# Overlapping the expert router and the last attention block's finish with the first two expert blocks: new PSUM banks for the transposed combine weights, a stepped `route_b`, and moved waits in all three engine streams

A Trainium2 kernel in raw Bass, reviewed for correctness before it was run.

## The reference

~~~python
import numpy as np
import jax
import jax.numpy as jnp
def _softmax(x, axis=-1):
    return jax.nn.softmax(x, axis=axis)
def _gelu(x):
    return jax.nn.gelu(x, approximate=True)
def _silu(x):
    return jax.nn.silu(x)
def _sigmoid(x):
    return jax.nn.sigmoid(x)
def _layernorm(x, axis=-1, eps=1e-05):
    m = jnp.mean(x, axis=axis, keepdims=True)
    v = jnp.var(x, axis=axis, keepdims=True)
    return (x - m) / jnp.sqrt(v + eps)
def _scatter_add(tgt, idx, src, axis=0):
    return tgt.at[idx].add(src)
def _segment_sum(src, seg, n):
    return jax.ops.segment_sum(src, seg, n)
kernel_name = 'mk_adj_ffn_d1_adj_r2_2ec9cd'
def setup_inputs(seed: int=0):
    np.random.seed(seed)
    _w = jnp.asarray
    def _rec_inputs():
        import jax
        import jax.numpy as jnp
        _gk = jax.random.key(seed)
        x = -0.0005207 + 1.001 * jax.random.normal(jax.random.fold_in(_gk, 1), (4096, 128), jnp.float32)
        _w = (1.0 + jnp.arange(4096, dtype=jnp.float32)) ** (-0.5)
        _w = _w / _w.mean()
        _pij = jnp.clip(0.000976562 * _w[:, None] * _w[None, :], 0.0, 1.0)
        _a = jax.random.uniform(jax.random.fold_in(_gk, 2), (4096, 4096)) < _pij
        adj = _a.astype(jnp.int32)
        return (x, adj)
    x, adj = _rec_inputs()
    def _L0_gnn_setup():
        import jax, jax.numpy as jnp
        import numpy as np
        N, D, H = (4096, 128, 128)
        NEG_BIG = -1000000000.0
        LEAKY_SLOPE = 0.01
        key = jax.random.key(seed)
        ks = jax.random.split(key, 6)
        inlayer = jax.random.normal(ks[0], (N, D), jnp.float32)
        inlayer2 = jax.random.normal(ks[1], (N, D), jnp.float32)
        adj_mat = jax.random.randint(ks[2], (N, N), 0, 2, jnp.int32)
        W = jax.random.uniform(ks[3], (H, D), jnp.float32, -1.0, 1.0) * np.float32(np.sqrt(6.0 / (D + H)))
        b = jnp.zeros((H,), jnp.float32)
        w1 = jax.random.uniform(ks[4], (H,), jnp.float32, -1.0, 1.0) * np.float32(np.sqrt(6.0 / (H + 1)))
        b1 = jnp.zeros((1,), jnp.float32)
        w2 = jax.random.uniform(ks[5], (H,), jnp.float32, -1.0, 1.0) * np.float32(np.sqrt(6.0 / (H + 1)))
        b2 = jnp.zeros((1,), jnp.float32)
        return {'inlayer': inlayer, 'inlayer2': inlayer2, 'adj_mat': adj_mat, 'W': W, 'b': b, 'w1': w1, 'b1': b1, 'w2': w2, 'b2': b2}
    _L0_gnn_all = _L0_gnn_setup()
    _L0_gnn_in = {k: v for k, v in _L0_gnn_all.items() if k in ('inlayer2', 'W', 'b', 'w1', 'b1', 'w2', 'b2')}
    del _L0_gnn_all
    def _L0_ffn_setup():
        import jax, jax.numpy as jnp
        import numpy as np
        B, T, D, H, E = (16, 2048, 128, 256, 8)
        key = jax.random.key(seed)
        ks = jax.random.split(key, 5)
        x = jax.random.normal(ks[0], (B, T, D), dtype=jnp.float32)
        gate_w = jax.random.normal(ks[1], (D, E), dtype=jnp.float32) * 0.02
        gate_b = jnp.zeros((E,), dtype=jnp.float32)
        W1 = jax.random.normal(ks[2], (E, D, H), dtype=jnp.float32) * 0.02
        b1 = jnp.zeros((E, H), dtype=jnp.float32)
        W2 = jax.random.normal(ks[3], (E, H, D), dtype=jnp.float32) * 0.02
        b2 = jnp.zeros((E, D), dtype=jnp.float32)
        return {'x': x, 'gate_w': gate_w, 'gate_b': gate_b, 'W1': W1, 'b1': b1, 'W2': W2, 'b2': b2}
    _L0_ffn_all = _L0_ffn_setup()
    _L0_ffn_in = {k: v for k, v in _L0_ffn_all.items() if k in ('gate_w', 'gate_b', 'W1', 'b1', 'W2', 'b2')}
    del _L0_ffn_all
    return {'x': x, 'adj': adj, 'L0_gnn_inlayer2': _L0_gnn_in['inlayer2'], 'L0_gnn_W': _L0_gnn_in['W'], 'L0_gnn_b': _L0_gnn_in['b'], 'L0_gnn_w1': _L0_gnn_in['w1'], 'L0_gnn_b1': _L0_gnn_in['b1'], 'L0_gnn_w2': _L0_gnn_in['w2'], 'L0_gnn_b2': _L0_gnn_in['b2'], 'L0_ffn_gate_w': _L0_ffn_in['gate_w'], 'L0_ffn_gate_b': _L0_ffn_in['gate_b'], 'L0_ffn_W1': _L0_ffn_in['W1'], 'L0_ffn_b1': _L0_ffn_in['b1'], 'L0_ffn_W2': _L0_ffn_in['W2'], 'L0_ffn_b2': _L0_ffn_in['b2']}
def reference(x, adj, L0_gnn_inlayer2, L0_gnn_W, L0_gnn_b, L0_gnn_w1, L0_gnn_b1, L0_gnn_w2, L0_gnn_b2, L0_ffn_gate_w, L0_ffn_gate_b, L0_ffn_W1, L0_ffn_b1, L0_ffn_W2, L0_ffn_b2):
    import jax
    import jax.numpy as jnp
    def _L0_gnn_ref(inlayer, inlayer2, adj_mat, W, b, w1, b1, w2, b2):
        import jax, jax.numpy as jnp
        import numpy as np
        N, D, H = (4096, 128, 128)
        NEG_BIG = -1000000000.0
        LEAKY_SLOPE = 0.01
        h = inlayer2 @ W.T + b
        f1 = h @ w1 + b1
        f2 = h @ w2 + b2
        logits = f1[:, None] + f2[None, :]
        bias_mat = NEG_BIG * (1.0 - (adj_mat > 0).astype(jnp.float32))
        coefs = jax.nn.softmax(jax.nn.leaky_relu(logits, LEAKY_SLOPE) + bias_mat, axis=-1)
        vals = coefs @ inlayer
        return vals
    def _L0_ffn_ref(x, gate_w, gate_b, W1, b1, W2, b2):
        import jax, jax.numpy as jnp
        import numpy as np
        B, T, D, H, E = (16, 2048, 128, 256, 8)
        Bb, Tt, Dd = x.shape
        Ee = gate_w.shape[1]
        xf = x.reshape(-1, Dd)
        N = xf.shape[0]
        logits = xf @ gate_w + gate_b
        probs = jax.nn.softmax(logits, axis=-1)
        top2_vals, top2_idx = jax.lax.top_k(probs, 2)
        cw = jnp.zeros((N, Ee), dtype=xf.dtype).at[jnp.arange(N)[:, None], top2_idx].add(top2_vals)
        def step(acc, params):
            w1, bb1, w2, bb2, we = params
            h = jax.nn.gelu(xf @ w1 + bb1, approximate=False)
            y = h @ w2 + bb2
            return (acc + we[:, None] * y, None)
        out, _ = jax.lax.scan(step, jnp.zeros_like(xf), (W1, b1, W2, b2, cw.T))
        return out.reshape(Bb, Tt, Dd)
    x = x + _L0_gnn_ref(_layernorm(x, axis=-1), L0_gnn_inlayer2, adj, L0_gnn_W, L0_gnn_b, L0_gnn_w1, L0_gnn_b1, L0_gnn_w2, L0_gnn_b2)
    x = x + _L0_ffn_ref(_layernorm(x, axis=-1)[None], L0_ffn_gate_w, L0_ffn_gate_b, L0_ffn_W1, L0_ffn_b1, L0_ffn_W2, L0_ffn_b2)[0]
    return x
_drawn_inputs = setup_inputs
def setup_inputs(seed=0):
    import zlib
    import numpy as np
    out = dict(_drawn_inputs(seed))
    spreads = {'L0_gnn_b': (0.0, 0.1),
     'L0_ffn_gate_b': (0.0, 0.585),
     'L0_ffn_b1': (0.0, 0.8),
     'L0_ffn_b2': (0.0, 0.436)}
    factors = {'L0_ffn_gate_w': 3.314, 'L0_ffn_W1': 7.767, 'L0_ffn_W2': 7.089}
    for name, (base, spread) in spreads.items():
        noise = np.random.default_rng([zlib.crc32(name.encode()), seed]).standard_normal(out[name].shape)
        drawn = base * np.exp(spread * noise) if base else spread * noise
        out[name] = jnp.asarray(drawn.astype(out[name].dtype))
    for name, factor in factors.items():
        out[name] = (out[name] * factor).astype(out[name].dtype)
    return out
~~~

## The kernel before

This version passed the check below.

Parts that the change does not touch are left out, as marked.

~~~python
from contextlib import ExitStack
import concourse.bass as bass
from concourse import mybir
P = 128
ALU = mybir.AluOpType
ACT = mybir.ActivationFunctionType
F32 = mybir.dt.float32
F16 = mybir.dt.float16
U8 = mybir.dt.uint8
U32 = mybir.dt.uint32
I32 = mybir.dt.int32
AX_X = mybir.AxisListType.X
RMAX = bass.bass_isa.ReduceOp.max
SLOPE = 0.01
STEEP = 1.0 - SLOPE
LN_EPS = 1e-5
X_SCALE = 1024.0
W_SCALE = 256.0
C_SCALE = 64.0
def gnn_moe_kernel(nc, x, adj, in2, gnn_w, gnn_b, gnn_w1, gnn_b1, gnn_w2, gnn_b2,
                   gate_w, gate_b, W1, b1, W2, b2, out):
    N, D = x.shape
    E, _, H = W1.shape
    NK = N // P
    ST = 512
    NS = N // ST
    TS = ST // P
    Q = 4
    QJ = N // Q
    NB = QJ // P
    PR = 64
    NP = ST // PR
    PS_ = PR // 32
    SLOTS = 4
    CR = 4
    FC = H // P
    LAG = 3
    assert D == P and NS % 2 == 0 and E % 4 == 0 and FC == 2 and NP == 2 * SLOTS
    with ExitStack() as ctx:
        def sb(name, shape, dt=F32):
            return ctx.enter_context(nc.sbuf_tensor(name, shape, dt))
        def sem(name):
            return ctx.enter_context(nc.semaphore(name))
        bank = ctx.enter_context(nc.psum_tensor("bank", [P, 8, 512], F32))
# ... lines 45 to 48 left out
        Y = sb("Y", [P, NK, D])
# ... lines 50 to 122 left out
        HR = 4
# ... lines 124 to 139 left out
        G = c[:, 3, 0:2 * D].rearrange("p (v d) -> p v d", v=2)
# ... lines 141 to 205 left out
        cwt_ready = sem("cwt_ready")
        cwt_copied = sem("cwt_copied")
        h_ready = sem("h_ready")
        gelu_done = sem("gelu_done")
        web_ready = sem("web_ready")
        hw_done = sem("hw_done")
        hh_done = sem("hh_done")
        hl_done = sem("hl_done")
# ... lines 214 to 216 left out
        out_added = sem("out_added")
        out_free = sem("out_free")
        def need(eng, s, v):
            if not (isinstance(v, int) and v <= 0):
                eng.wait_ge(s, v)
        def by_chunk(t):
            return t.rearrange("(q b a e) d -> q a b e d", q=Q, b=NB, a=32, e=4)
        adj_v = adj.rearrange("(t s i) (q j) -> t q i s j", s=PS_, i=32, q=Q)
        out_v = out.rearrange("(n t p) d -> n p t d", t=TS, p=P)
        dst_k = lambda t, q: t[32 * q:32 * q + 32].rearrange("a (b e) d -> a b (e d)", e=4)
        sums = bank[:, 5:8:2, :].rearrange("p b (t c) -> p b t c", c=256)
        ROWS = (1, 2, 5, 6, 7, 0)
        CONV_POOL, CONV_DVE = (2,), (6,)
        AHEAD = 8
        ROUTE = ((0, NK - 2 * TS, 0), (NK - 2 * TS, NK, 1))
        BA = (0, 2, 3)
        block = ctx.enter_context(nc.Block())
        @block.sync
        def _(sp):
            half = NB // 2
            def load_adj(s, p):
                need(sp, conv_done, s * NP + p - SLOTS + 1)
                for q in range(Q):
                    sp.dma_start(stage[32 * q:32 * q + 32, p % SLOTS], adj_v[s * NP + p, q]).then_inc(adj_in[p % SLOTS], 16)
            for b in (0, half):
                for q in range(Q):
                    sp.dma_start(dst_k(in2_j, q)[:, b:b + half],
                                 by_chunk(in2)[q].rearrange("a b e d -> a b (e d)")[:, b:b + half]).then_inc(in2_in[b // half], 16)
            load_adj(0, 0)
            for q in range(Q):
                sp.dma_start(dst_k(x_j, q), by_chunk(x)[q].rearrange("a b e d -> a b (e d)")).then_inc(xj_in, 16)
# ... lines 248 to 259 left out
            sp.dma_start(w1raw, W1.rearrange("e d f -> d e f")).then_inc(w_in, 16)
            sp.dma_start(w2raw, W2.rearrange("e (c f) d -> f (e c) d", c=FC)).then_inc(w_in, 16)
            for p in range(SLOTS, NP):
                load_adj(2, p)
            with sp.Fori(3, NS) as s:
                for p in range(NP):
                    load_adj(s, p)
            with sp.Fori(0, NS) as st:
                sp.wait_ge(out_added, st + 1)
                sp.dma_start(out_v[st], out_sb).then_inc(out_free, 16)
            sp.wait_ge(out_free, 16 * NS + 1)
        @block.gpsimd
        def _(pool):
# ... lines 273 to 292 left out
            for n in range(2):
                pool.wait_ge(in2_in[n], 64)
                part = slice(n * NK // 2, (n + 1) * NK // 2)
                pool.tensor_tensor(prod2[:, part], in2_j[:, part], G[:, 1:2].to_broadcast([P, NK // 2, D]),
                                   ALU.mult).then_inc(prod2_ready, 1)
            pool.wait_ge(pmax_ready, 1)
            pool.partition_all_reduce(all_max[:], part_max[:], P, RMAX).then_inc(amax_ready, 1)
            for p in CONV_POOL:
                pool.wait_ge(adj_in[p % SLOTS], 64 * (p // SLOTS + 1))
                pool.wait_ge(turned, p - 1)
                pool.wait_ge(conv_done, p)
                pool.tensor_scalar(mask[:, p % 2], stage[:, p % SLOTS], 0.0, None, ALU.is_gt).then_inc(conv_done, 1)
            pool.wait_ge(mv1_ready, 1)
            pool.wait_ge(rs1_ready, 1)
# ... lines 307 to 310 left out
            pool.wait_ge(xin_made, 1)
            pool.tensor_tensor(xin, xin, wide(rs1[:]), ALU.mult).then_inc(xin_step, 1)
            pool.wait_ge(xin_step, 1)
            n, steps = NK // 2, 6
            while n:
                pool.tensor_tensor(xin[:, 0:n], xin[:, 0:n], xin[:, n:2 * n], ALU.add).then_inc(pool_step, 1)
                steps += 1
                pool.wait_ge(pool_step, steps)
                n //= 2
            pool.drain().then_inc(xin_sum, 1)
            def split(n, raw, hi, lo):
                pool.wait_ge(w_in, 32)
                pool.tensor_scalar(raw, raw, W_SCALE, None, ALU.mult).then_inc(w_step, 1)
                pool.wait_ge(w_step, 2 * n + 1)
                pool.tensor_copy(hi, raw).then_inc(w_step, 1)
                pool.wait_ge(w_step, 2 * n + 2)
                pool.tensor_tensor(lo, raw, hi, ALU.subtract).then_inc(wsplit, 1)
            def post(s):
# ... lines 329 to 331 left out
                pool.wait_ge(att_ready, s + 1)
                pool.tensor_tensor(xs[:], xn2[:], xown[:], ALU.add).then_inc(xs_ready, 1)
                pool.tensor_tensor(own, xn2[:], xown[:], ALU.add).then_inc(x2_kept, 1)
                pool.drain()
            pool.wait_ge(xn_in, 16)
# ... lines 337 to 343 left out
        def _(act):
# ... lines 345 to 352 left out
            for n, (dst, src) in enumerate(small):
                if len(src.shape) == 3:
                    src = src.rearrange("p a e -> p (a e)")
                act.dma_start(dst, src).then_inc(small_in if n < 4 else late_in, 16)
            def convert(s, p):
                act.wait_ge(adj_in[p % SLOTS], 64 * (s * 2 + p // SLOTS + 1))
# ... lines 359 to 377 left out
            act.wait_ge(b1_ready, 1)
            act.activation(b1T[:], bank[:, 3, 0:E * FC], ACT.Copy).then_inc(b1_copied, 1)
            def post_a(s, par):
                act.wait_ge(c_used, s * NK + NK)
                act.activation(oT[:], bank[:, par, :], ACT.Copy).then_inc(oT_copied, 1)
            def post_b(s):
                act.wait_ge(rinv_ready, s + 1)
                for t in range(TS):
                    ins = act.activation(xn2[:, t], sums[:, t // 2, t % 2, 0:D], ACT.Copy, scale=rinv[:, t:t + 1])
                ins.then_inc(att_ready, 1)
            def post_std(s):
                act.wait_ge(mv2_ready, s + 1)
                act.activation(sd2[:], mv2[:, :, 1], ACT.Sqrt, bias=eps[:]).then_inc(sd2_ready, 1)
            def post_c(s):
                act.wait_ge(x2_kept, s + 1)
                act.wait_ge(nmr_ready, s + 1)
                for t in range(TS):
                    ins = act.activation(xn2[:, t], xs[:, t], ACT.Identity, bias=nmr[:, t:t + 1], scale=rs2[:, t:t + 1])
                ins.then_inc(xn2_ready, 1)
            def post_d(s):
                act.wait_ge(xt_ready, s + 1)
                act.activation(xh[:, bass.ds(s * ST, ST)], bank[:, 5, :], ACT.Copy, scale=X_SCALE).then_inc(xh_ready, 1)
            def route_exp(n0, n1, r):
                act.wait_ge(lgd_ready, r + 1)
                act.activation(pr[:, n0:n1], lg[:, n0:n1], ACT.Exp).then_inc(pr_ready, 1)
            def route_copy(n0, n1, r):
                for n in range(n0, n1, 8):
                    m = min(8, n1 - n)
                    src = bank[0:2 * E, 7 if r else BA[n // 8], 0:m * P // 2].bitcast(F16)
                    act.wait_ge(cwt_ready, n // 8 + 1)
                    act.activation(cwT[:, P * n:P * (n + m)], src, ACT.Copy).then_inc(cwt_copied, 1)
            def supertile(s, par, first=False, last=False):
                for p in range(NP):
                    if first:
# ... lines 412 to 416 left out
                    if p == 0 and not first:
                        post_a(s - 1, 1 - par)
                    if last and p == 0:
                        route_exp(*ROUTE[0])
                    if p == 2 and not first:
                        post_b(s - 1)
                    if p == 3 and not first:
                        post_std(s - 1)
                    if p == 4 and not first:
                        post_c(s - 1)
                    if p == 5 and not first:
                        post_d(s - 1)
            for p in range(5, NP):
                if p not in CONV_DVE:
                    act.wait_ge(conv_done, p)
                    convert(0, p)
            act.wait_ge(y_rows, AHEAD + 1)
            supertile(0, 0, first=True)
            with act.Fori(0, NS // 2 - 1) as i:
                supertile(i * 2 + 1, 1)
                supertile(i * 2 + 2, 0)
            supertile(NS - 1, 1, last=True)
            route_copy(*ROUTE[0])
            post_a(NS - 1, 1)
            def gelu(j, e):
                for f in range(FC):
                    act.wait_ge(h_ready, FC * j + f + 1)
                    if f == 0:
                        need(act, hw_done, j - 1)
                    act.activation(h[:, e % 2, f], bank[:, 2 * ((e + 1) % 2) + f, :], ACT.Gelu,
                                   bias=b1T[:, FC * e + f:FC * e + f + 1],
                                   scale=1.0 / (X_SCALE * W_SCALE)).then_inc(gelu_done, 1)
            def high(j, e):
                act.wait_ge(hw_done, j + 1)
                need(act, ffn2_done, j + 1 - HR)
                act.activation(hh[:, e % HR], hw[:, e % 2], ACT.Copy).then_inc(hh_done, 1)
            def copy_y(st):
                act.wait_ge(ffn2_done, (st + 1) * E)
                act.activation(y_sb, bank[:, 6, :], ACT.Copy, scale=1.0 / (C_SCALE * W_SCALE)).then_inc(y_copied, 1)
            def experts(st, first=False):
                for e in range(E):
                    if e == LAG and not first:
                        copy_y(st - 1)
                    gelu(st * E + e, e)
                    if e or not first:
                        high(st * E + e - 1, (e - 1) % E)
                    if first and e == 1:
                        post_b(NS - 1)
                    if first and e == 2:
                        post_std(NS - 1)
                        post_c(NS - 1)
                    if first and e == 4:
                        post_d(NS - 1)
                    if first and e == 6:
                        route_exp(*ROUTE[1])
            experts(0, first=True)
            route_copy(*ROUTE[1])
            with act.Fori(1, NS) as st:
                experts(st)
            high(NS * E - 1, E - 1)
            copy_y(NS - 1)
        @block.vector
        def _(dve):
            steps = [0, 0]
            def link(ins):
                steps[0] += 1
                ins.then_inc(dve_step, 1)
                dve.wait_ge(dve_step, steps[0])
            dve.memset(ones[:], 1.0)
            dve.memset(sig_bias[:], -500.0)
            link(dve.memset(eps[:], LN_EPS))
            dve.drain().then_inc(dve_const, 1)
            dve.wait_ge(small_in, 64)
            dve.tensor_scalar(w_rep[:, 0], ones[:], w_col[:, 0:1], None, ALU.mult)
            dve.tensor_scalar(w_rep[:, 1], ones[:], w_col[:, 1:2], None, ALU.mult)
            dve.tensor_scalar(b_rep, ones[:], b_col[:], None, ALU.mult).then_inc(brep_done, 1)
            dve.wait_ge(gc_done, 1)
            dve.tensor_copy(G, bank[:, 4, 0:2 * D].rearrange("p (v d) -> p v d", v=2)).then_inc(g_copied, 1)
            dve.wait_ge(g_copied, 1)
            for n in range(2):
                part = slice(n * NK // 2, (n + 1) * NK // 2)
                dve.wait_ge(in2_in[n], 64)
                link(dve.tensor_tensor(prod1[:, part], in2_j[:, part], G[:, 0:1].to_broadcast([P, NK // 2, D]), ALU.mult))
                dve.tensor_reduce(f1_col[:, part], prod1[:, part], AX_X, ALU.add).then_inc(f1_made, 1)
                dve.wait_ge(prod2_ready, n + 1)
                dve.tensor_reduce(f2_col[:, part], prod2[:, part], AX_X, ALU.add).then_inc(f2_made, 1)
            dve.wait_ge(late_in, 16 * 7)
            dve.tensor_tensor(c12[:], bank[:, 4, 2 * D:2 * D + 2], gb12[:], ALU.add)
            dve.wait_ge(f1_made, 2)
            dve.wait_ge(f2_made, 2)
            link(dve.tensor_scalar(nf2[:], f2_col[:], -1.0, None, ALU.mult))
            dve.tensor_reduce(part_max[:, 0:1], f1_col[:], AX_X, ALU.max)
            dve.tensor_reduce(part_max[:, 1:2], f2_col[:], AX_X, ALU.max)
            dve.tensor_reduce(part_max[:, 2:3], nf2[:], AX_X, ALU.max).then_inc(pmax_ready, 1)
            dve.wait_ge(xj_in, 64)
            for k in range(NK // 8):
# ... lines 513 to 523 left out
            dve.scalar_tensor_tensor(bias_r[:], F2, STEEP, tmp[:, 5:6], ALU.mult, ALU.subtract)
            dve.tensor_scalar(bias_u[:], F2, -1.0, None, ALU.mult).then_inc(bias_ready, 1)
            at = maskT[:].rearrange("p r s b i e -> p r s b e i")
            at32v = maskT[:].rearrange("p r s b i e -> p r s (b i e)").bitcast(U32)
# ... lines 528 to 532 left out
            def convert(p):
                dve.wait_ge(adj_in[p % SLOTS], 64 * (p // SLOTS + 1))
                dve.wait_ge(turned, p - 1)
                dve.wait_ge(conv_done, p)
                dve.tensor_scalar(mask[:, p % 2], stage[:, p % SLOTS], 0.0, None, ALU.is_gt).then_inc(conv_done, 1)
            turn(0, 0, 0)
            for k in range(NK // 8, NK):
# ... lines 540 to 545 left out
            for k in range(NK):
                ins = dve.bn_aggr(mv1[:, k], st1[:, k])
            ins.then_inc(mv1_ready, 1)
            dve.wait_ge(ru_exp, 2)
            dve.tensor_copy(Y[:, :, D - 1], u_col[:]).then_inc(y_rows, 1)
# ... lines 551 to 558 left out
            def row_chunk(k):
                dve.tensor_scalar(Y[:, k, 0:D - 1], x_j[:, k, 0:D - 1], mv1[:, k, 0:1], ru[:, k:k + 1],
                                  ALU.subtract, ALU.mult).then_inc(y_rows, 1)
            for k in range(AHEAD):
                row_chunk(k)
# ... lines 564 to 567 left out
            POST = 2
            def post_0(s):
                dve.wait_ge(oT_copied, s + 1)
                dve.tensor_scalar(empty[:], oT[:], 0.0, None, ALU.is_equal).then_inc(empty_ready, 1)
            def post_a(s):
                dve.wait_ge(n_ready, s + 1)
                dve.reciprocal(rinv[:].rearrange("p (b t) -> p b t", b=2), sums[:, :, :, D]).then_inc(rinv_ready, 1)
            def post_b(s, n):
                if n == 0:
                    dve.wait_ge(xs_ready, s + 1)
                    for t in range(TS):
                        ins = dve.bn_stats(st2[:, t], xs[:, t])
                    ins.then_inc(post_step, 1)
                if n == 1:
                    for t in range(TS):
                        ins = dve.bn_aggr(mv2[:, t], st2[:, t])
                    ins.then_inc(mv2_ready, 1)
                if n == 2:
                    dve.wait_ge(sd2_ready, s + 1)
                    dve.reciprocal(rs2[:], sd2[:]).then_inc(post_step, 1)
                if n == 3:
                    dve.scalar_tensor_tensor(nmr[:], mv2[:, :, 0], -1.0, rs2[:], ALU.mult, ALU.mult).then_inc(nmr_ready, 1)
            def post_c(s):
                cols = bass.ds(s * ST, ST)
                dve.wait_ge(xh_ready, s + 1)
                dve.scalar_tensor_tensor(xl[:, cols], bank[:, 5, :], X_SCALE, xh[:, cols], ALU.mult,
                                         ALU.subtract).then_inc(xl_ready, 1)
            def post_d(s):
                dve.wait_ge(lgp_ready, s + 1)
                dve.scalar_tensor_tensor(lg[:, bass.ds(s * TS, TS), :], bank[:, 7, 0:TS * E].rearrange("p (t e) -> p t e", e=E),
                                         1.0 / (X_SCALE * W_SCALE), gateb_sb[:].unsqueeze(1).to_broadcast([P, TS, E]),
                                         ALU.mult, ALU.add).then_inc(lg_kept, 1)
            def route_a(n0, n1, r):
                dve.wait_ge(lg_kept, NS - 2 * (1 - r))
                L = lg[:, n0:n1, :]
                link(dve.tensor_reduce(rowv[:, 0, n0:n1], L, AX_X, ALU.max))
                tt(L, L, rowv[:, 0, n0:n1].unsqueeze(2).to_broadcast([P, n1 - n0, E]), ALU.subtract).then_inc(lgd_ready, 1)
            def route_b(n0, n1, r):
                L, Pr, code_, s1, s2 = (t[:, n0:n1, :] for t in (lg, pr, code, sel1, sel2))
                row = lambda v: rowv[:, v, n0:n1]
                tok = lambda v: row(v).unsqueeze(2).to_broadcast([P, n1 - n0, E])
                dve.wait_ge(pr_ready, r + 1)
                dve.tensor_reduce(row(1), Pr, AX_X, ALU.add)
                link(dve.tensor_reduce(row(2), Pr, AX_X, ALU.max))
                for chosen, t in ((s1, Pr), (s2, L)):
                    link(tt(code_, t, tok(2), ALU.is_equal))
                    link(tt(code_, code_, order[:].unsqueeze(1).to_broadcast([P, n1 - n0, E]), ALU.mult))
                    link(dve.tensor_reduce(row(3), code_, AX_X, ALU.max))
                    link(tt(chosen, code_, tok(3), ALU.is_equal))
                    if chosen is s1:
                        link(dve.scalar_tensor_tensor(L, s1, -2.0, Pr, ALU.mult, ALU.add))
                        link(dve.tensor_reduce(row(2), L, AX_X, ALU.max))
                link(tt(s1, s1, s2, ALU.add))
                dve.reciprocal(row(0), row(1))
                link(tt(Pr, Pr, s1, ALU.mult))
                link(dve.scalar_tensor_tensor(Pr, Pr, C_SCALE, tok(0), ALU.mult, ALU.mult))
                link(dve.tensor_copy(cw16[:, n0:n1, 0:E], Pr))
                tt(cw16[:, n0:n1, E:2 * E], Pr, cw16[:, n0:n1, 0:E], ALU.subtract).then_inc(cw_ready, 1)
            BN = (12, 13, 17, 18)
            def supertile(s, par, first=False, last=False):
                for k in range(NK):
                    if k == 0:
                        dve.wait_ge(turned, (s + 1) * NP)
                    if first and k == 0:
                        dve.wait_ge(grow_ready, NB)
                    need(dve, c_used, s * NK + k - CR + 1)
                    if not first and k in (BN[1], BN[3]):
                        dve.wait_ge(post_step, (s - 1) * POST + (1 if k == BN[1] else 2))
                    dve.scalar_tensor_tensor(
                        c[:, k % CR].rearrange("p (s i) -> p s i", i=32),
                        g_row[:, bass.ds(s * ST, ST)].rearrange("p (s i) -> p s i", i=32), r_col[:, k:k + 1],
                        at[:, par, :, k // 4, k % 4, :], ALU.max, ALU.mult).then_inc(c_ready, 1)
                    if k % 4 == 3 and not last:
                        turn(s + 1, k // 4, 1 - par)
                    if not first and k == 5:
                        post_0(s - 1)
                    if not first and k == 8:
                        post_a(s - 1)
                    if not first and k in BN:
                        post_b(s - 1, BN.index(k))
                    if not first and k == 25:
                        post_c(s - 1)
                    if not first and k == 30:
                        post_d(s - 1)
                    if first and k == 16:
                        dve.wait_ge(late_in, 16 * 7)
                        link(dve.tensor_scalar(gate_h[:], gate_sb[:], W_SCALE, None, ALU.mult))
                        dve.scalar_tensor_tensor(gate_l[:], gate_sb[:], W_SCALE, gate_h[:], ALU.mult,
                                                 ALU.subtract).then_inc(gate_split, 1)
                        link(dve.tensor_scalar(b2h[:], b2_sb[:], W_SCALE, None, ALU.mult))
                        dve.scalar_tensor_tensor(b2l[:], b2_sb[:], W_SCALE, b2h[:], ALU.mult,
                                                 ALU.subtract).then_inc(b2_split, 1)
                    if last and k == 3:
                        route_a(*ROUTE[0])
                    if last and k == 11:
                        route_b(*ROUTE[0])
                    if first and k == NK - 2:
                        dve.wait_ge(S_ready, 1)
                        dve.wait_ge(xn_in, 16)
                        link(dve.tensor_copy(all_rows[:, 0:D], bank[:, 3, 0:D]))
                        link(dve.tensor_scalar(all_rows[:], all_rows[:], ident[:, D - 1:D], None, ALU.mult))
                        link(dve.tensor_copy(all_h[:], all_rows[:]))
                        dve.tensor_tensor(all_l[:], all_rows[:], all_h[:], ALU.subtract).then_inc(all_ready, 1)
            supertile(0, 0, first=True)
            with dve.Fori(0, NS // 2 - 1) as i:
                supertile(i * 2 + 1, 1)
                supertile(i * 2 + 2, 0)
            supertile(NS - 1, 1, last=True)
            def weigh(j, e):
                dve.wait_ge(gelu_done, FC * (j + 1))
                dve.wait_ge(web_ready, j + 1)
                need(dve, hl_done, j - 1)
                dve.tensor_tensor(hw[:, e % 2], h[:, e % 2], bank[:, 4, :].unsqueeze(1).to_broadcast([P, FC, ST]),
                                  ALU.mult).then_inc(hw_done, 1)
            def low(j, e):
                dve.wait_ge(hh_done, j + 1)
                need(dve, ffn2_done, j + 1 - HR)
                dve.tensor_tensor(hl[:, e % HR], hw[:, e % 2], hh[:, e % HR], ALU.subtract).then_inc(hl_done, 1)
            def add_out(st):
                dve.wait_ge(yt_ready, st + 1)
                dve.wait_ge(out_free, st * 16 + 1)
                dve.tensor_tensor(out_sb, bank[:, 5, :].rearrange("p (t d) -> p t d", d=D),
                                  x2[:, bass.ds(st * TS, TS), :], ALU.add).then_inc(out_added, 1)
            def experts(st, first=False):
                for e in range(E):
                    weigh(st * E + e, e)
                    if e or not first:
                        low(st * E + e - 1, (e - 1) % E)
                    if e == LAG + 1 and not first:
                        add_out(st - 1)
                    if first and e == 0:
                        post_0(NS - 1)
                    if first and e == 1:
                        post_a(NS - 1)
                    if first and e == 2:
                        for n in range(4):
                            if n in (1, 3):
                                dve.wait_ge(post_step, (NS - 1) * POST + (n + 1) // 2)
                            post_b(NS - 1, n)
                    if first and e == 4:
                        post_c(NS - 1)
                    if first and e == 5:
                        post_d(NS - 1)
                    if first and e == 6:
                        route_a(*ROUTE[1])
                    if first and e == 7:
                        route_b(*ROUTE[1])
            dve.memset(eps[:], LN_EPS).then_inc(out_free, 1)
            experts(0, first=True)
            with dve.Fori(1, NS) as st:
                experts(st)
            low(NS * E - 1, E - 1)
            add_out(NS - 1)
        @block.tensor
        def _(pe):
            mm = pe.matmul
            pe.wait_ge(brep_done, 1)
            for v in range(2):
                mm(bank[:, 4, D * v:D * v + D], w_rep[:, v], W_sb[:], start=True, stop=True)
            mm(bank[:, 4, 2 * D:2 * D + 2], b_rep, w_col[:], start=True, stop=True).then_inc(gc_done, 1)
            pe.wait_ge(pool_const, 1)
            pe.wait_ge(late_in, 16 * 7)
            pe.transpose(bank[:, 3, 0:E * FC], b1_sb[:], ident[0:E * FC, 0:E * FC]).then_inc(b1_ready, 1)
            for b in range(NB):
                pe.wait_ge(f1_made, 1 if b < NB // 2 else 2)
                need(pe, grow_ready, b - len(ROWS) + 1)
                for e in range(4):
                    k = 4 * b + e
                    ins = mm(bank[:, ROWS[b % len(ROWS)], P * e:P * e + P], f1_col[:, k:k + 1].to_broadcast([P, P]),
                             ident[:], start=True, stop=True)
                ins.then_inc(f1row_ready, 1)
            def post_a(s):
                pe.wait_ge(oT_copied, s + 1)
                for t in range(TS):
                    mm(sums[:, t // 2, t % 2, 0:D + 1], oT[:, P * t:P * t + P], back[:, 0:D + 1], start=True, stop=False)
                    if t == 0:
                        pe.wait_ge(empty_ready, s + 1)
                    mm(sums[:, t // 2, t % 2, 0:D + 1], empty[:, P * t:P * t + P], all_h[:], start=False, stop=False)
                    ins = mm(sums[:, t // 2, t % 2, 0:D + 1], empty[:, P * t:P * t + P], all_l[:], start=False, stop=True)
                ins.then_inc(n_ready, 1)
            def post_b(s):
                pe.wait_ge(xn2_ready, s + 1)
                for t in range(TS):
                    ins = pe.transpose(bank[:, 5, P * t:P * t + P], xn2[:, t], ident[:])
                ins.then_inc(xt_ready, 1)
            def post_c(s):
                pe.wait_ge(xl_ready, s + 1)
                for t in range(TS):
                    toks = bass.ds(s * ST + P * t, P)
                    dst = bank[:, 7, E * t:E * t + E]
                    mm(dst, xh[:, toks], gate_h[:], start=True, stop=False)
                    mm(dst, xl[:, toks], gate_h[:], start=False, stop=False)
                    ins = mm(dst, xh[:, toks], gate_l[:], start=False, stop=True)
                ins.then_inc(lgp_ready, 1)
            def route(n0, n1, r):
                pe.wait_ge(cw_ready, r + 1)
                for n in range(n0, n1, 8):
                    m = min(8, n1 - n)
                    dst = bank[0:2 * E, 7 if r else BA[n // 8], :].bitcast(F16)
                    for t in range(m):
                        ins = pe.transpose(dst[:, P * t:P * t + P], cw16[:, n + t], ident16[:])
                    ins.then_inc(cwt_ready, 1)
            def supertile(s, par, first=False, last=False):
                for k in range(NK):
                    if first:
# ... lines 773 to 775 left out
                    if first and k == NK - 8:
                        pe.wait_ge(xin_sum, 1)
                        pe.wait_ge(gate_split, 1)
                        mm(bank[:, 3, 0:D], ones[:], xin[:, 0], start=True, stop=True).then_inc(S_ready, 1)
                    if not first and k == 4:
                        post_a(s - 1)
                    if not first and k == 19:
                        post_b(s - 1)
                    if not first and k == 24:
                        post_c(s - 1)
                    if last and k == 28:
                        route(*ROUTE[0])
            pe.wait_ge(b1_copied, 1)
            pe.wait_ge(grow_ready, NB)
            supertile(0, 0, first=True)
            pe.wait_ge(all_ready, 1)
            with pe.Fori(0, NS // 2 - 1) as i:
                supertile(i * 2 + 1, 1)
                supertile(i * 2 + 2, 0)
            supertile(NS - 1, 1, last=True)
            pe.wait_ge(cwt_copied, len(BA))
            pe.wait_ge(wsplit, 2)
            pe.wait_ge(b2_split, 1)
            def ffn1(j, e, st):
                cols = bass.ds(st * ST, ST)
                need(pe, gelu_done, FC * (j - 1))
                for f in range(FC):
                    wh, wl = w1h[:, e, P * f:P * f + P], w1l[:, e, P * f:P * f + P]
                    dst = bank[:, 2 * ((e + 1) % 2) + f, :]
                    mm(dst, wh, xh[:, cols], start=True, stop=False)
                    mm(dst, wh, xl[:, cols], start=False, stop=False)
                    mm(dst, wl, xh[:, cols], start=False, stop=True).then_inc(h_ready, 1)
            def spread(j, e, st):
                mm(bank[:, 4, :], sel[:, e], cwT[:, bass.ds(st * ST, ST)], start=True, stop=True).then_inc(web_ready, 1)
            def ffn2(j, e, st):
                dst = bank[:, 6, :]
                if e == 0:
                    need(pe, y_copied, st)
                pe.wait_ge(hl_done, j + 1)
                for f in range(FC):
                    wh, wl, r = w2h[:, FC * e + f], w2l[:, FC * e + f], e % HR
                    mm(dst, wh, hh[:, r, f], start=(e == 0 and f == 0), stop=False)
                    mm(dst, wh, hl[:, r, f], start=False, stop=False)
                    ins = mm(dst, wl, hh[:, r, f], start=False, stop=(e == E - 1 and f == FC - 1))
                ins.then_inc(ffn2_done, 1)
                if e == 0:
                    cols = bass.ds(st * ST, ST)
                    mm(dst, b2h[:], cwT[:, cols], start=False, stop=False)
                    mm(dst, b2l[:], cwT[:, cols], start=False, stop=False)
            def turn_y(st):
                pe.wait_ge(y_copied, st + 1)
                for t in range(TS):
                    ins = pe.transpose(bank[:, 5, P * t:P * t + P], y_sb[:, P * t:P * t + P], ident[:])
                ins.then_inc(yt_ready, 1)
            def experts(st, first=False):
                for e in range(E):
                    ffn1(st * E + e, e, st)
                    need(pe, hw_done, st * E + e)
                    if e >= LAG:
                        ffn2(st * E + e - LAG, e - LAG, st)
                    elif not first:
                        ffn2(st * E + e - LAG, e - LAG + E, st - 1)
                    if e == LAG and not first:
                        turn_y(st - 1)
                    spread(st * E + e, e, st)
                    if first and e == 0:
                        post_a(NS - 1)
                    if first and e == 3:
                        post_b(NS - 1)
                    if first and e == 4:
                        post_c(NS - 1)
                    if first and e == E - 1:
                        route(*ROUTE[1])
                        pe.wait_ge(cwt_copied, len(BA) + 1)
            experts(0, first=True)
            with pe.Fori(1, NS) as st:
                experts(st)
            for e in range(E - LAG, E):
                ffn2((NS - 1) * E + e, e, NS - 1)
            turn_y(NS - 1)
_INS = ["x", "adj", "L0_gnn_inlayer2", "L0_gnn_W", "L0_gnn_b", "L0_gnn_w1", "L0_gnn_b1", "L0_gnn_w2", "L0_gnn_b2",
        "L0_ffn_gate_w", "L0_ffn_gate_b", "L0_ffn_W1", "L0_ffn_b1", "L0_ffn_W2", "L0_ffn_b2"]
def kernel(**inputs):
    import numpy as np
    import concourse.bacc as bacc
    from concourse.bass_utils import run_bass_kernel_spmd
    nc = bacc.Bacc("TRN2", target_bir_lowering=False, num_devices=1)
    arrays, args = {}, []
    for name in _INS:
        a = np.ascontiguousarray(inputs[name])
        arrays[f"in_{name}"] = a
        args.append(nc.dram_tensor(f"in_{name}", a.shape, mybir.dt.from_np(a.dtype), kind="ExternalInput").ap())
    out = nc.dram_tensor("out", inputs["x"].shape, F32, kind="ExternalOutput").ap()
    gnn_moe_kernel(nc, *args, out)
    r = run_bass_kernel_spmd(nc, [arrays], core_ids=[0])
    return r.results[0]["out"]
~~~

## The change

The change shortens the hand-over from the attention phase to the expert phase. The first routing pass is cut into sixteen steps that VectorE runs between attention tiles instead of as one serial chain. The second pass moves into a separately unrolled second expert block. The transposed combine weights now land in banks 4, 6 and 0, so TensorE can start the first expert's matmuls in banks 2 and 3 before all copies are done. The wait for `hw_done` moves into `ffn2`, so most of that group's matmuls no longer stand behind it.

~~~diff
--- before.py
+++ after.py
@@ -228,9 +228,9 @@
         ROWS = (1, 2, 5, 6, 7, 0)
         CONV_POOL, CONV_DVE = (2,), (6,)
         AHEAD = 8
         ROUTE = ((0, NK - 2 * TS, 0), (NK - 2 * TS, NK, 1))
-        BA = (0, 2, 3)
+        BA = (4, 6, 0)
         block = ctx.enter_context(nc.Block())
         @block.sync
         def _(sp):
             half = NB // 2
@@ -452,27 +452,30 @@
                 act.activation(hh[:, e % HR], hw[:, e % 2], ACT.Copy).then_inc(hh_done, 1)
             def copy_y(st):
                 act.wait_ge(ffn2_done, (st + 1) * E)
                 act.activation(y_sb, bank[:, 6, :], ACT.Copy, scale=1.0 / (C_SCALE * W_SCALE)).then_inc(y_copied, 1)
-            def experts(st, first=False):
+            def experts(st, first=False, second=False):
                 for e in range(E):
                     if e == LAG and not first:
                         copy_y(st - 1)
+                    if first and e == 1:
+                        post_b(NS - 1)
                     gelu(st * E + e, e)
                     if e or not first:
                         high(st * E + e - 1, (e - 1) % E)
-                    if first and e == 1:
-                        post_b(NS - 1)
-                    if first and e == 2:
+                    if first and e == 3:
                         post_std(NS - 1)
+                    if first and e == 4:
                         post_c(NS - 1)
-                    if first and e == 4:
+                    if first and e == 5:
                         post_d(NS - 1)
-                    if first and e == 6:
+                    if second and e == 1:
                         route_exp(*ROUTE[1])
+                    if second and e == 6:
+                        route_copy(*ROUTE[1])
             experts(0, first=True)
-            route_copy(*ROUTE[1])
-            with act.Fori(1, NS) as st:
+            experts(1, second=True)
+            with act.Fori(2, NS) as st:
                 experts(st)
             high(NS * E - 1, E - 1)
             copy_y(NS - 1)
         @block.vector
@@ -605,27 +608,55 @@
             def route_b(n0, n1, r):
                 L, Pr, code_, s1, s2 = (t[:, n0:n1, :] for t in (lg, pr, code, sel1, sel2))
                 row = lambda v: rowv[:, v, n0:n1]
                 tok = lambda v: row(v).unsqueeze(2).to_broadcast([P, n1 - n0, E])
+                def mark(ins):
+                    steps[0] += 1
+                    ins.then_inc(dve_step, 1)
+                    return steps[0]
                 dve.wait_ge(pr_ready, r + 1)
                 dve.tensor_reduce(row(1), Pr, AX_X, ALU.add)
-                link(dve.tensor_reduce(row(2), Pr, AX_X, ALU.max))
+                done = mark(dve.tensor_reduce(row(2), Pr, AX_X, ALU.max))
                 for chosen, t in ((s1, Pr), (s2, L)):
-                    link(tt(code_, t, tok(2), ALU.is_equal))
-                    link(tt(code_, code_, order[:].unsqueeze(1).to_broadcast([P, n1 - n0, E]), ALU.mult))
-                    link(dve.tensor_reduce(row(3), code_, AX_X, ALU.max))
-                    link(tt(chosen, code_, tok(3), ALU.is_equal))
+                    yield
+                    dve.wait_ge(dve_step, done)
+                    done = mark(tt(code_, t, tok(2), ALU.is_equal))
+                    yield
+                    dve.wait_ge(dve_step, done)
+                    done = mark(tt(code_, code_, order[:].unsqueeze(1).to_broadcast([P, n1 - n0, E]), ALU.mult))
+                    yield
+                    dve.wait_ge(dve_step, done)
+                    done = mark(dve.tensor_reduce(row(3), code_, AX_X, ALU.max))
+                    yield
+                    dve.wait_ge(dve_step, done)
+                    done = mark(tt(chosen, code_, tok(3), ALU.is_equal))
                     if chosen is s1:
-                        link(dve.scalar_tensor_tensor(L, s1, -2.0, Pr, ALU.mult, ALU.add))
-                        link(dve.tensor_reduce(row(2), L, AX_X, ALU.max))
-                link(tt(s1, s1, s2, ALU.add))
+                        yield
+                        dve.wait_ge(dve_step, done)
+                        done = mark(dve.scalar_tensor_tensor(L, s1, -2.0, Pr, ALU.mult, ALU.add))
+                        yield
+                        dve.wait_ge(dve_step, done)
+                        done = mark(dve.tensor_reduce(row(2), L, AX_X, ALU.max))
+                yield
+                dve.wait_ge(dve_step, done)
                 dve.reciprocal(row(0), row(1))
-                link(tt(Pr, Pr, s1, ALU.mult))
-                link(dve.scalar_tensor_tensor(Pr, Pr, C_SCALE, tok(0), ALU.mult, ALU.mult))
-                link(dve.tensor_copy(cw16[:, n0:n1, 0:E], Pr))
+                done = mark(tt(s1, s1, s2, ALU.add))
+                yield
+                dve.wait_ge(dve_step, done)
+                done = mark(tt(Pr, Pr, s1, ALU.mult))
+                yield
+                dve.wait_ge(dve_step, done)
+                done = mark(dve.scalar_tensor_tensor(Pr, Pr, C_SCALE, tok(0), ALU.mult, ALU.mult))
+                yield
+                dve.wait_ge(dve_step, done)
+                done = mark(dve.tensor_copy(cw16[:, n0:n1, 0:E], Pr))
+                yield
+                dve.wait_ge(dve_step, done)
                 tt(cw16[:, n0:n1, E:2 * E], Pr, cw16[:, n0:n1, 0:E], ALU.subtract).then_inc(cw_ready, 1)
+            ROUTE_STEPS = 16
             BN = (12, 13, 17, 18)
             def supertile(s, par, first=False, last=False):
+                router = route_b(*ROUTE[0])
                 for k in range(NK):
                     if k == 0:
                         dve.wait_ge(turned, (s + 1) * NP)
                     if first and k == 0:
@@ -658,10 +689,10 @@
                         dve.scalar_tensor_tensor(b2l[:], b2_sb[:], W_SCALE, b2h[:], ALU.mult,
                                                  ALU.subtract).then_inc(b2_split, 1)
                     if last and k == 3:
                         route_a(*ROUTE[0])
-                    if last and k == 11:
-                        route_b(*ROUTE[0])
+                    if last and 9 <= k < 9 + ROUTE_STEPS:
+                        next(router, None)
                     if first and k == NK - 2:
                         dve.wait_ge(S_ready, 1)
                         dve.wait_ge(xn_in, 16)
                         link(dve.tensor_copy(all_rows[:, 0:D], bank[:, 3, 0:D]))
@@ -687,35 +718,37 @@
                 dve.wait_ge(yt_ready, st + 1)
                 dve.wait_ge(out_free, st * 16 + 1)
                 dve.tensor_tensor(out_sb, bank[:, 5, :].rearrange("p (t d) -> p t d", d=D),
                                   x2[:, bass.ds(st * TS, TS), :], ALU.add).then_inc(out_added, 1)
-            def experts(st, first=False):
+            def experts(st, first=False, second=False):
+                router = route_b(*ROUTE[1])
                 for e in range(E):
+                    if first and e == 0:
+                        post_0(NS - 1)
+                        post_a(NS - 1)
                     weigh(st * E + e, e)
                     if e or not first:
                         low(st * E + e - 1, (e - 1) % E)
                     if e == LAG + 1 and not first:
                         add_out(st - 1)
-                    if first and e == 0:
-                        post_0(NS - 1)
-                    if first and e == 1:
-                        post_a(NS - 1)
-                    if first and e == 2:
-                        for n in range(4):
+                    if first and e in (2, 3):
+                        for n in (0, 1) if e == 2 else (2, 3):
                             if n in (1, 3):
                                 dve.wait_ge(post_step, (NS - 1) * POST + (n + 1) // 2)
                             post_b(NS - 1, n)
-                    if first and e == 4:
+                    if first and e == 5:
                         post_c(NS - 1)
-                    if first and e == 5:
+                    if first and e == 7:
                         post_d(NS - 1)
-                    if first and e == 6:
+                    if second and e == 0:
                         route_a(*ROUTE[1])
-                    if first and e == 7:
-                        route_b(*ROUTE[1])
+                    if second and 1 <= e < 5:
+                        for _ in range(ROUTE_STEPS // 4):
+                            next(router, None)
             dve.memset(eps[:], LN_EPS).then_inc(out_free, 1)
             experts(0, first=True)
-            with dve.Fori(1, NS) as st:
+            experts(1, second=True)
+            with dve.Fori(2, NS) as st:
                 experts(st)
             low(NS * E - 1, E - 1)
             add_out(NS - 1)
         @block.tensor
@@ -792,9 +825,8 @@
             with pe.Fori(0, NS // 2 - 1) as i:
                 supertile(i * 2 + 1, 1)
                 supertile(i * 2 + 2, 0)
             supertile(NS - 1, 1, last=True)
-            pe.wait_ge(cwt_copied, len(BA))
             pe.wait_ge(wsplit, 2)
             pe.wait_ge(b2_split, 1)
             def ffn1(j, e, st):
                 cols = bass.ds(st * ST, ST)
@@ -806,17 +838,19 @@
                     mm(dst, wh, xl[:, cols], start=False, stop=False)
                     mm(dst, wl, xh[:, cols], start=False, stop=True).then_inc(h_ready, 1)
             def spread(j, e, st):
                 mm(bank[:, 4, :], sel[:, e], cwT[:, bass.ds(st * ST, ST)], start=True, stop=True).then_inc(web_ready, 1)
-            def ffn2(j, e, st):
+            def ffn2(j, e, st, hw_read=0):
                 dst = bank[:, 6, :]
                 if e == 0:
                     need(pe, y_copied, st)
                 pe.wait_ge(hl_done, j + 1)
                 for f in range(FC):
                     wh, wl, r = w2h[:, FC * e + f], w2l[:, FC * e + f], e % HR
                     mm(dst, wh, hh[:, r, f], start=(e == 0 and f == 0), stop=False)
                     mm(dst, wh, hl[:, r, f], start=False, stop=False)
+                    if f == FC - 1:
+                        need(pe, hw_done, hw_read)
                     ins = mm(dst, wl, hh[:, r, f], start=False, stop=(e == E - 1 and f == FC - 1))
                 ins.then_inc(ffn2_done, 1)
                 if e == 0:
                     cols = bass.ds(st * ST, ST)
@@ -826,30 +860,36 @@
                 pe.wait_ge(y_copied, st + 1)
                 for t in range(TS):
                     ins = pe.transpose(bank[:, 5, P * t:P * t + P], y_sb[:, P * t:P * t + P], ident[:])
                 ins.then_inc(yt_ready, 1)
-            def experts(st, first=False):
+            def experts(st, first=False, second=False):
                 for e in range(E):
+                    if first and e == 0:
+                        pe.wait_ge(cwt_copied, 1)
+                        spread(0, 0, 0)
+                    if first and e == 1:
+                        pe.wait_ge(cwt_copied, len(BA))
+                        post_a(NS - 1)
                     ffn1(st * E + e, e, st)
-                    need(pe, hw_done, st * E + e)
                     if e >= LAG:
-                        ffn2(st * E + e - LAG, e - LAG, st)
-                    elif not first:
-                        ffn2(st * E + e - LAG, e - LAG + E, st - 1)
+                        ffn2(st * E + e - LAG, e - LAG, st, st * E + e)
+                    elif first:
+                        need(pe, hw_done, e)
+                    else:
+                        ffn2(st * E + e - LAG, e - LAG + E, st - 1, st * E + e)
                     if e == LAG and not first:
                         turn_y(st - 1)
-                    spread(st * E + e, e, st)
-                    if first and e == 0:
-                        post_a(NS - 1)
-                    if first and e == 3:
+                    if e or not first:
+                        spread(st * E + e, e, st)
+                    if first and e == 5:
                         post_b(NS - 1)
-                    if first and e == 4:
+                    if first and e == 6:
                         post_c(NS - 1)
-                    if first and e == E - 1:
+                    if second and e == 5:
                         route(*ROUTE[1])
-                        pe.wait_ge(cwt_copied, len(BA) + 1)
             experts(0, first=True)
-            with pe.Fori(1, NS) as st:
+            experts(1, second=True)
+            with pe.Fori(2, NS) as st:
                 experts(st)
             for e in range(E - LAG, E):
                 ffn2((NS - 1) * E + e, e, NS - 1)
             turn_y(NS - 1)
~~~

## The check

The check is the build for the chip, then a run in the instruction-level simulator with its race detector on. The run must end, and the outputs must be finite and agree with the reference within bounds. The ways it can end:

A. it passes
B. a data race: two accesses to the same memory (SBUF, PSUM or DRAM) that nothing orders, a PSUM bank conflict among them
C. a semaphore race: a wait that different increments can meet, or an increment or clear that is not ordered with a wait and can change what the wait sees
D. deadlock or hang: instructions wait on each other for ever, whether the build finds the cycle, the simulator stops, or the run times out
E. NaN or inf turns up in an output or on the way
F. wrong values: finite, but they differ from the reference by more than the check allows
G. a read of memory that was never written or still holds another tile's data, or an access out of bounds
H. the build refuses the kernel: no space, an operand or instruction that the hardware rules do not allow, or a check of the builder such as low-precision accumulation
I. the chip stops the program with an error

## The review, before the run

Constants: NK=32, NS=8, E=8, FC=2, LAG=3, HR=4. Routing pass 0 covers tiles 0–23 and pass 1 covers tiles 24–31.

**Banks 4, 6, 0 for pass 0.**
- PE transposes at k==28 of the last supertile. That supertile has par=1 and accumulates in bank 1, so bank 0 is idle. ACT's earlier read of bank 0 is covered by `oT_copied` in `post_a(NS-2)`.
- Bank 4 was last read for `c12`, long before `cw_ready`. Bank 6 was freed by `grow_ready, NB`.
- Afterwards `spread(0, 0, 0)` overwrites bank 4 behind `cwt_copied, 1`, and it reads cwT columns 0–511 of the 1024 copied by then.
- `ffn1(0)` uses banks 2 and 3, which no route copy touches any more. Their old contents are covered by `all_ready`, `b1_copied` and `grow_ready`.
- `ffn1(1)` uses banks 0 and 1. It stands behind `cwt_copied, len(BA)` and, through `post_a(NS-1)`, behind `oT_copied` for bank 1. Bank 6 is first reused at e==3. Safe.

**Generator count.** `route_b` has 6 yields for s1, 4 for s2 and 5 after the loop. That makes 15 yields and 16 segments.
- The last supertile calls `next` for k=9..24, 16 times. The second block calls it 4×4 times. Both passes reach `cw_ready`, and pass 0 does so at k=24, before PE waits at k==28.
- Every segment waits for the preceding `done`. The unmarked `reciprocal` precedes a marked instruction on the same in-order engine.

**Bank 4 between experts.** `spread(j)` must follow `weigh(j-1)`, so it needs `hw_done` ≥ j.
- For the first block at e=1,2 this is `need(pe, hw_done, e)`. Elsewhere it is `hw_read = st*E+e` before `ffn2`'s last matmul. The tail calls use 0 and no spread follows them.
- `web_ready` still gets exactly one increment per expert.

**Deadlock, first block.**
- DVE now runs `post_a(NS-1)` before `weigh(0)`. PE reaches its `post_a` at e=1 after `ffn1(0)`, with no wait on `weigh`. ACT has finished all three copies and `oT` before its first `gelu`. No cycle.
- ACT e=1 waits for `rinv_ready`, which DVE gives at e=0.
- `mv2_ready` (DVE e=2) → `post_std` (ACT e=3) → `nmr_ready` (DVE e=3) → `post_c` (ACT e=4) → PE `post_b` (e=5) → ACT `post_d` (e=5) → DVE `post_c` (e=5) → PE `post_c` (e=6) → DVE `post_d` (e=7). Each waiter comes after what its producer needs; for example `spread(5)` needs `hw_done` 5 from `weigh(4)`.

**Second block.**
- `route_a` needs `lg_kept` 8, given at DVE e=7 of the first block. `route_exp` at ACT e=1 feeds the generator at DVE e=1. `cw_ready` 2 comes at DVE e=4, PE transposes at e=5, and ACT copies at e=6 with `cwt_ready` 4.
- `add_out(0)` at e==4 needs `turn_y(0)` at PE e=3, then `copy_y(0)`, then `ffn2(7)` at PE e=2. Fine.
- Bank 7's last reader, DVE `post_d(NS-1)`, precedes `cw_ready` 2.

**Dropped wait on the fourth copy.** cwT columns 3072–4095 are read from st=6. ACT's copy stands before `gelu(15)`. PE's `ffn1(17)` waits for `gelu_done` 32, so the read is ordered transitively.

**Banks 5 and 7.** PE `post_b(NS-1)` overwrites `sums` after `xn2_ready`, which follows ACT's read and, through `rinv_ready`, DVE's. `turn_y(0)` follows `xl_ready`.

**Post buffers.** `post_step` waits are 7·2+1 and 7·2+2, matching the two increments per block. The rewritten `eps` is ordered before `post_std(NS-1)` by `mv2_ready`.

**Shapes and numerics.** Arithmetic and layouts are unchanged. `Fori(2, NS)` gets the same symbolic expressions as before.

**Least trusted.** `y_sb` and `out_sb` are used like views, and their definitions are not shown. Pass 1 now uses `lg`, `pr`, `code`, `sel1`, `sel2` and `cw16` while `copy_y(0)` and `add_out(0)` write those views. Before, this overlap could not happen. A shared buffer would race. The likelier hosts are attention-phase buffers that are free by then, and nothing shown suggests a router buffer.

A 0.86, B 0.06, C 0.01, D 0.03, E 0.005, F 0.02, G 0.005, H 0.01, I 0.00

Forecast: A

## The result

The version passed the check.

## Which parts matter

Each of these was run through the same check:

- the change without its part at lines 707 to 796 (from `if first and e == 4:`) of the kernel before: deadlocked ("DeadlockException: Deadlock detected! / simulate(): machine quiescent with 40 timeline(s) still parked — deadlock: /   core 0 I-2096: parked on SemWait { wait: SyncWait { sync_type: semaphore, id: 172, ant_name: Some("gelu_done"), wait_mode: sem_ge_reg, wait_value: None, wait_reg: Some("DVE_tmp_2092") }, receive_overhead_ns: 11 }")
- the change without its part at lines 810 to 851 (from `def ffn2(j, e, st):`) of the kernel before: failed with a data race ("RaceCondition: Single-core race (core 0) / READ(share1) without proper synchronization with prior op WRITE(share1) which is Activation instruction #188, but this READ is only synchronized with Activation instructions through #187. / Prior Instruction I-802 : ACT Activation wait:S[cwt_ready]>=1 out=[dt.float16@share1_set+3328:[[8192, 16], [1, 1024]]] in=[dt.float16@bank_set+4096:[[8192, 16], [1, 1024]], 0, 1, 0] func=ActivationFunctionType.Copy  update:S[cwt_copied]++1")

## Why

**Stepped `route_b`.** The body now contains `yield`, so a plain call emits no instructions. It has 6 yields for `s1`, 4 for `s2` and 5 after the loop, which makes 16 segments, and `cw_ready` is incremented in the last. The supertile gives 16 `next` calls (k=9 to 24) and the second expert block gives 4 × 4. One call fewer would leave `cw_ready` short (not run).

The first left-out run fits this. It keeps several old lines together, among them DVE's `route_b(*ROUTE[1])` at e==7 of the first block, which builds a generator and drops it. It emits nothing, so `cw_ready` stays at 1.

In code order, PE in its second block at e=5 has issued `ffn1(13)` and `spread(13)`. It then stands in `route` at `pe.wait_ge(cw_ready, r + 1)` with r=1. DVE, which should have supplied that count, is already past the place and inside `Fori(1, NS)`. ACT at e=6 needs `h_ready` from `ffn1(14)`, and DVE needs `gelu_done` from `gelu(14)`. The printed wait is on `gelu_done` with a register value in `DVE_tmp_2092`, which fits a DVE wait inside that loop. The message names neither `cw_ready` nor the PE wait, so that link comes from the code.

**Combine weights before `spread`.** The change removes `pe.wait_ge(cwt_copied, len(BA))` ahead of the experts. In its place stand `pe.wait_ge(cwt_copied, 1)` before `spread(0, 0, 0)` and the wait for all three copies at e==1.

The second left-out run keeps the old PE expert code without the old wait. The detector reports a read of `share1` not ordered after the ACT copy that waits `S[cwt_ready]>=1`. Its source offset of 4096 fp16 elements is bank 4, and it writes 1024 columns. By code order the reader is `spread(0)`, although the message does not name it. The new wait closes exactly this: the first copy covers the 512 columns that `spread(0)` reads, and it also frees bank 4 for overwriting.

**Banks (4, 6, 0).** `ffn1(0)` writes banks 2 and 3, which hold no routing transposes. The first expert writes to banks 0 and 6 come after `cwt_copied, len(BA)`. Keeping `(0, 2, 3)` would let `ffn1(0)` write banks 2 and 3 before ACT had copied them out (not run).

**Bank 4 between experts.** `spread(j)` overwrites what `weigh(j-1)` reads. The guard is `need(pe, hw_done, hw_read)` inside `ffn2`, or `need(pe, hw_done, e)` at e=1 and 2 of the first block. Omitting the `elif first` wait would expose `spread(1)` and `spread(2)` (not run).

**Fourth copy.** ACT issues it before `gelu(15)`, and `ffn1(17)` waits for `gelu_done` 32. The first `spread` to read its columns is at st=6, later still.

**Not settled.** No run isolates the new bank choice, the moved ACT calls or the stepping in the last supertile. Most buffer definitions are among the left-out lines. The full pass covers their overlaps, but no line shown explains them.

## On a chip

The pass shows ordering and values in the simulator; no chip run is shown. The Trainium skill's PSUM page says a bank collision on hardware raises an error and can corrupt data, so the bank 4, 6 and 0 hand-overs by semaphore remain to be confirmed there. No timing is shown, so the intended gain in overlap is open too.

## The review in hindsight

The forecast was right. Two steps decided it, and the left-out runs bear on both. The segment count, "15 yields and 16 segments", was matched against 16 `next` calls, with the conclusion "Both passes reach `cw_ready`"; in the deadlocked run the second pass got no `next` call at all. The statement that `spread(0, 0, 0)` runs "behind `cwt_copied, 1`" names the ordering whose absence gave the data race.

The review did not state that a plain call of `route_b` now emits nothing. That is why both old call sites had to change together with the function.

Its remaining doubt was shared storage. The race report shows `cwT` itself lies in `share1`, so views were a fair concern, although the review named `y_sb` and `out_sb` as the likely views and not `cwT`. The definitions are left out, so the review could not close the doubt from code. The full pass reported no conflict.

## What to carry to other kernels

When a function that emits instructions becomes a generator, check that every call site drives it and count segments against `next` calls. An undriven call built without complaint here and showed up as a deadlock in the simulator. When a broad wait is replaced by narrower ones, find, on each engine, the first reader and the first overwriter of each buffer and PSUM bank it covered, and name the wait that now stands before each. Old waits and new call order have to move together, because half of such a change raced here.
